# A change to a kernel

A Trainium2 kernel in raw Bass. Each change is traced through the code before it is run; then its result is given, and at the end why.

## The inputs

The reference program's inputs, by name, type and shape:

~~~text
x: float32 [128, 64, 256]
cond_1024: float32 [128, 256]
L0_cond_norm1_g: float32 [256]
L0_cond_norm1_b: float32 [256]
L0_cond_Wq: float32 [256, 256]
L0_cond_Wk: float32 [256, 256]
L0_cond_Wv: float32 [256, 256]
L0_cond_Wo: float32 [256, 256]
L0_cond_norm2_g: float32 [256]
L0_cond_norm2_b: float32 [256]
L0_cond_W1: float32 [256, 1024]
L0_cond_W2: float32 [1024, 256]
L0_cond_ada_W: float32 [256, 1536]
L0_cond_ada_b: float32 [1536]
~~~

## The kernel

This version passes the check below. Parts that the changes do not touch are left out, as marked.

~~~python
from contextlib import ExitStack
import numpy as np
import concourse.bass as bass
from concourse import mybir
F32 = mybir.dt.float32
F16 = mybir.dt.float16
ALU = mybir.AluOpType
ACT = mybir.ActivationFunctionType
AX_X = mybir.AxisListType.X
P = 128
B, N, C = 128, 64, 256
H, D = 16, 16
F = 4 * C
KT = C // P
GB = 8
G = B // GB
T = 4
I = P // GB
GT = GB * N
J = H // 2
JK = J // KT
BP = GB // 2
FU = F // P
D1 = D + 1
EPS = 1e-5
W_SCALE = 64.0
V_SCALE = 4.0
X_SCALE = 16.0
QK_SCALE = 4.0
ROPE_SCALE = QK_SCALE / (W_SCALE * X_SCALE)
EXP_SCALE = D ** -0.5 / (QK_SCALE * QK_SCALE)
MAX_SCALE = QK_SCALE * QK_SCALE
O_SCALE = V_SCALE * X_SCALE
GATE1_SCALE = 1.0 / (O_SCALE * W_SCALE)
GATE2_SCALE = 1.0 / W_SCALE
GELU_SCALE = 1.0 / (W_SCALE * X_SCALE)
def build(nc, x, cond, g1, b1, wq, wk, wv, wo, g2, b2, w1, w2, ada_w, ada_b, rope, out):
    ctx = ExitStack()
    with ctx:
        def sb(name, shape, dt):
            return ctx.enter_context(nc.sbuf_tensor(name, shape, dt))
        def psum(name, shape, dt):
            return ctx.enter_context(nc.psum_tensor(name, shape, dt))
        def sem(name):
            return ctx.enter_context(nc.semaphore(name))
        x_g = x.rearrange("(g b) (i t) c -> g (b i) (t c)", b=GB, t=T)
        out_g = out.rearrange("(g b) (i t) c -> g (b i) (t c)", b=GB, t=T)
        mod_dram = nc.dram_tensor("mod_scratch", (B, 6, C), F32).ap()
# ... lines 49 to 73 left out
        n1_32 = sb("n1_32", [P, T, C], F32)
        n1_16 = sb("n1_16", [P, T, 2, C], F16)
# ... lines 76 to 118 left out
        def mod_row(s):
            return stage_mod[:, s] if s < 4 else stage_mod2[:, s - 4]
# ... lines 121 to 157 left out
        ln1_done = sem("ln1_done")
        ln1_hi = sem("ln1_hi")
        ln1_lo = sem("ln1_lo")
# ... lines 161 to 170 left out
        n1_out = sem("n1_out")
        n2_out = sem("n2_out")
# ... lines 173 to 192 left out
        exp_done = sem("exp_done")
# ... lines 194 to 199 left out
        o_lo = sem("o_lo")
# ... lines 201 to 213 left out
        def is_first(g):
            return isinstance(g, int) and g == 0
        def tok_v(q):
            return ps_tok[(q + q // 2) % 2]
        def tok_wo(t):
            return ps_tok[(t + 1) % 2]
        def tok_mlp(t):
            return ps_tok[t % 2]
        def gated_wo(t):
            return gated[:, (t + 1) % 2]
        def gated_mlp(t):
            return gated[:, t % 2]
        STACK_COUNT = 16 * 2 * J
        @block.sync
        def _(sp):
# ... lines 229 to 242 left out
            def load_mod(dst, g, s0, s1, done):
                sp.wait_ge(mod_stored, 16)
                src = mod_g[g][:, s0:s1, :].rearrange("b s c -> b (s c)")
                rows = src.unsqueeze(1).to_broadcast([GB, I, (s1 - s0) * C])
                sp.dma_start(dst.rearrange("p s c -> p (s c)"), rows).then_inc(done, 16)
            def restack(i):
                for part, done, ready in ((0, hi_stacked, qk_hi), (1, lo_stacked, qk_lo)):
                    for qk, src, stack, block_of in ((0, q_16, q_stack, (0, 2)), (1, k_16, k_stack, (0, 1))):
                        for kt in range(KT):
                            sp.wait_ge(ready, i * 8 + 4 * qk + 2 * kt + 2)
                            if part == qk == kt == 0 and not is_first(i):
                                sp.wait_ge(st_ps, i * GB)
                            row = 32 * block_of[part]
                            for j in range(JK):
                                sp.dma_start(stack[row:row + 32, JK * kt + j],
                                             src[32 * j:32 * j + 32, kt, part]).then_inc(done, 16)
            def restack_v(i):
                sp.wait_ge(v_hi, i * BP + BP)
                sp.wait_ge(v_lo, i * BP + BP)
                for a in range(2):
                    for b in range(2):
                        src = v_16[N * b:N * b + N, :, a].rearrange("m q h j e -> m q (h j e)")
                        dst = v_diag[N * a:N * a + N, b:GB:2, a].rearrange("m q h j e -> m q (h j e)")
                        sp.dma_start(dst, src).then_inc(v_stacked, 16)
            def stack_max(i, half):
                sp.wait_ge(smaxT_done, i * BP + 2 * half + 2)
                cols = slice(half * 2 * P, half * 2 * P + 2 * P)
                for a in range(2):
                    src = smaxT[a:H:2, cols]
                    sp.dma_start(q_stack[96 + a:97 + a, :, cols], src).then_inc(smax_stacked[half], 16)
            def iteration(i, project, attend, mlp2, norm_next):
                if attend:
                    if not is_first(i - 1):
                        sp.wait_ge(mid_done, (i - 1) * T)
                        sp.wait_ge(ln2_done, (i - 1) * T)
                        sp.wait_ge(mod_stored, 16)
                    sp.dma_start(x_res[:].rearrange("p t c -> p (t c)"), x_g[i - 1]).then_inc(x_res_loaded, 16)
                    load_mod(mod2[:], i - 1, 2, 5, mod2_loaded)
                if mlp2:
                    if not is_first(i - 2):
                        sp.wait_ge(gated2, (i - 2) * T)
                    load_mod(mod3[:], i - 2, 5, 6, mod3_loaded)
                if norm_next:
                    sp.wait_ge(ln1_done, i * T + T)
                    sp.wait_ge(mod_stored, 16)
                    sp.dma_start(x_in[:].rearrange("p t c -> p (t c)"), x_g[i + 1]).then_inc(x_loaded, 16)
                    load_mod(mod1[:], i + 1, 0, 2, mod1_loaded)
                if attend:
                    stack_max(i - 1, 0)
                    stack_max(i - 1, 1)
                if project:
                    restack(i)
                    if not is_first(i):
                        sp.wait_ge(pv_ps, i * BP)
                    restack_v(i)
                if mlp2:
                    sp.wait_ge(out_done, (i - 1) * T)
                    sp.wait_ge(mod_stored, 16)
                    sp.dma_start(out_g[i - 2], out_sb[:].rearrange("p t c -> p (t c)")).then_inc(stored, 16)
                if attend:
                    sp.wait_ge(mid_done, i * T)
                    sp.dma_start(x_late[:], x_mid[:]).then_inc(x_late_copied, 16)
# ... lines 305 to 317 left out
        def _(pool):
# ... lines 319 to 333 left out
            pool.affine_select(out=k_sel, in_=k_sel, compare_op=ALU.not_equal, fill=-MAX_SCALE, base=0,
                               pattern=[[0, J * GB], [-1, 2], [0, N]], channel_multiplier=1).then_inc(selector, 1)
            pool.wait_ge(selector, 1)
            def norm_rstd(k, g, var, done):
                pool.wait_ge(var, g + 1)
                pool.tensor_tensor(rstd[:, k], var_eps[:, k], minus_half[:], ALU.pow).then_inc(done, 1)
            def norm_lo(g, n32, n16, hi, lo):
                for t in range(T):
                    pool.wait_ge(hi, g * T + t + 1)
                    pool.tensor_tensor(n16[:, t, 1], n32[:, t], n16[:, t, 0], ALU.subtract).then_inc(lo, 1)
            def rotary_sum(i, c):
                pool.wait_ge(rope_half, i * 8 + 2 * c + 2)
                if c >= 2 or not is_first(i):
                    pool.wait_ge(qk_lo, i * 8 + 2 * c - 2)
                pool.tensor_tensor(qk_32[:, c % 2], rope_c[:, c % 2], rope_s[:, c % 2], ALU.add).then_inc(rope_sum, 1)
            def q_low(i, c):
                pool.wait_ge(qk_hi, i * 8 + 2 * c + 2)
                if c == 0 and not is_first(i):
                    pool.wait_ge(lo_stacked, i * STACK_COUNT)
                pool.tensor_tensor(q_16[:, c, 1], qk_32[:, c % 2], q_16[:, c, 0], ALU.subtract).then_inc(qk_lo, 2)
            def o_low(g, q):
                pool.wait_ge(o_hi, g * BP + q + 1)
                pool.tensor_tensor(o_16[:, q, 1], o_32[:, q % 2], o_16[:, q, 0], ALU.subtract).then_inc(o_lo, 1)
            def p_low(g, b):
                pool.wait_ge(p_hi, g * GB + b + 1)
                pool.tensor_tensor(p_16[:, b % 4, 1], p_32[:, b % 4], p_16[:, b % 4, 0], ALU.subtract).then_inc(p_lo[1], 1)
            def h_low(g, u):
                pool.wait_ge(h_hi, g * FU + u + 1)
                pool.tensor_tensor(h_16[:, u, 1], h_32[:, u % 3], h_16[:, u, 0], ALU.subtract).then_inc(h_lo[1], 1)
            def residual_2(g, t):
                pool.wait_ge(gated2, g * T + t + 1)
                if t == 0:
                    pool.wait_ge(x_late_copied, g * 16 + 16)
                    if not is_first(g):
                        pool.wait_ge(stored, g * 16)
                pool.tensor_tensor(out_sb[:, t], gated_mlp(t), x_late[:, t], ALU.add).then_inc(out_done, 1)
            def iteration(i, project, attend, mlp2, norm_next):
                if project:
                    rotary_sum(i, 0)
                    q_low(i, 0)
                    rotary_sum(i, 1)
                    q_low(i, 1)
                    rotary_sum(i, 2)
                if norm_next:
                    norm_rstd(0, i + 1, ln1_var, ln1_rstd)
                if attend:
                    p_low(i - 1, 1)
                    p_low(i - 1, 3)
                    o_low(i - 1, 0)
                if project:
                    rotary_sum(i, 3)
                if attend:
                    p_low(i - 1, 5)
                    o_low(i - 1, 1)
                    p_low(i - 1, 7)
                    o_low(i - 1, 2)
                if mlp2:
                    residual_2(i - 2, 0)
                if attend:
                    o_low(i - 1, 3)
                    for t in range(T):
                        pool.wait_ge(gated1, (i - 1) * T + t + 1)
                        if t == 0:
                            pool.wait_ge(x_res_loaded, i * 16)
                            if not is_first(i - 1):
                                pool.wait_ge(x_late_copied, (i - 1) * 16)
                        pool.tensor_tensor(x_mid[:, t], gated_wo(t), x_res[:, t], ALU.add).then_inc(mid_done, 1)
                    norm_rstd(1, i - 1, ln2_var, ln2_rstd)
                    if mlp2:
                        residual_2(i - 2, 1)
                if norm_next:
                    norm_lo(i + 1, n1_32, n1_16, ln1_hi, ln1_lo)
                if attend:
                    norm_lo(i - 1, n2_32, n2_16, ln2_hi, ln2_lo)
                elif mlp2:
                    residual_2(i - 2, 1)
                if mlp2:
                    residual_2(i - 2, 2)
                    residual_2(i - 2, 3)
                if attend:
                    for u in range(1, FU, 2):
                        h_low(i - 1, u)
            norm_rstd(0, 0, ln1_var, ln1_rstd)
            norm_lo(0, n1_32, n1_16, ln1_hi, ln1_lo)
            iteration(0, True, False, False, True)
            iteration(1, True, True, False, True)
            iteration(2, True, True, True, True)
            with pool.Fori(3, G - 1) as i:
                iteration(i, True, True, True, True)
            iteration(G - 1, True, True, True, False)
            iteration(G, False, True, True, False)
            iteration(G + 1, False, False, True, False)
        @block.scalar
        def _(act):
            act.wait_ge(cond_in, 16)
            act.activation(cond_e, cond_sb, ACT.Exp, scale=-1.0).then_inc(cond_exp, 1)
            act.wait_ge(condT_ps, 1)
# ... lines 431 to 442 left out
            act.activation(w_2[:, 0], stage_w2, ACT.Copy, scale=W_SCALE).then_inc(w_hi, 1)
            def norm_hi(g, n32, n16, done, hi):
                for t in range(T):
                    act.wait_ge(done, g * T + t + 1)
                    act.activation(n16[:, t, 0], n32[:, t], ACT.Copy).then_inc(hi, 1)
            def q_k_high(i, c):
                act.wait_ge(rope_sum, i * 4 + c + 1)
                if c == 0 and not is_first(i):
                    act.wait_ge(hi_stacked, i * STACK_COUNT)
                    act.wait_ge(lo_stacked, i * STACK_COUNT)
                if c < 2:
                    act.activation(q_16[:, c, 0], qk_32[:, c % 2], ACT.Copy).then_inc(qk_hi, 2)
                else:
                    for a in range(2):
                        act.activation(k_16[:, c - 2, 0, :, a], qk_32[:, c % 2].rearrange("p (b n) -> p b n", n=N),
                                       ACT.Identity, scale=parity[:, a:a + 1]).then_inc(qk_hi, 1)
            def v_high(i, q):
                act.wait_ge(v_ps, i * BP + q + 1)
                if q == 0 and not is_first(i):
                    act.wait_ge(v_stacked, i * 64)
                act.activation(v_16[:, q, :, 0, :, 0:D], tok_v(q).rearrange("p (a j r) -> p a j r", a=2, r=D),
                               ACT.Copy).then_inc(v_hi, 1)
            def max_out(g, q):
                act.wait_ge(smaxT_ps, g * BP + q + 1)
                if q == 0 and not is_first(g):
                    for half in range(2):
                        act.wait_ge(smax_stacked[half], g * 32)
                act.activation(smaxT[:, q * P:q * P + P], ps_smaxT[q % 2], ACT.Copy,
                               scale=1.0 / MAX_SCALE).then_inc(smaxT_done, 1)
            def soft_exp(g, b):
                act.wait_ge(st_ps, g * GB + b + 1)
                if b >= 4 or not is_first(g):
                    act.wait_ge(p_lo[b % 2], g * BP + b // 2 - 1)
                act.activation(p_32[:, b % 4], ps_score[b % 2][:], ACT.Exp, scale=EXP_SCALE).then_inc(exp_done, 1)
            def p_high(g, b):
                act.wait_ge(exp_done, g * GB + b + 1)
                if b % 2 == 0 and (b >= 4 or not is_first(g)):
                    act.wait_ge(pv_ps, g * BP + b // 2 - 1)
                act.activation(p_16[:, b % 4, 0], p_32[:, b % 4], ACT.Copy).then_inc(p_hi, 1)
            def load_table(func):
                act.activation(table_probe[:], parity[:, 0:1], func).then_inc(table_loaded, 1)
            def n1_copy_out(g, t):
                act.wait_ge(n1_turned, g * T + t + 1)
                dst = n1T[:].rearrange("p h k (b t i) -> p (h k) b t i", t=T, i=I)[:, :, :, t]
                act.activation(dst, ps_turn[t % 2].rearrange("p h k (b i) -> p (h k) b i", i=I),
                               ACT.Copy).then_inc(n1_out, 1)
            def gelu(g, u):
                act.wait_ge(h_ps, g * FU + u + 1)
                if u == 0 and not is_first(g):
                    for n in range(2):
                        act.wait_ge(h_lo[n], g * (FU // 2))
                elif u >= 3:
                    act.wait_ge(h_lo[(u - 3) % 2], g * (FU // 2) + (u - 3) // 2 + 1)
                act.activation(h_32[:, u % 3], ps_proj[u % 2][:], ACT.Gelu, scale=GELU_SCALE).then_inc(gelu_done, 1)
            def h_high(g, u):
                act.wait_ge(gelu_done, g * FU + u + 1)
                if u == 0 and not is_first(g):
                    act.wait_ge(mlp_ps, g * T)
                act.activation(h_16[:, u, 0], h_32[:, u % 3], ACT.Copy).then_inc(h_hi, 1)
            def o_high(g, q):
                act.wait_ge(o_done, g * BP + q + 1)
                act.activation(o_16[:, q, 0], o_32[:, q % 2], ACT.Copy).then_inc(o_hi, 1)
            def iteration(i, project, attend, mlp2, norm_next):
                g = i - 1
                def softmax_pair(b):
                    if attend:
                        soft_exp(g, b)
                        soft_exp(g, b + 1)
                        p_high(g, b)
                        p_high(g, b + 1)
                if project:
                    q_k_high(i, 0)
                if attend:
                    max_out(g, 0)
                    max_out(g, 1)
                if project:
                    q_k_high(i, 1)
                if attend:
                    max_out(g, 2)
                    max_out(g, 3)
                softmax_pair(0)
                if project:
                    q_k_high(i, 2)
                softmax_pair(2)
                if project:
                    v_high(i, 0)
                if attend:
                    o_high(g, 0)
                    soft_exp(g, 4)
                    soft_exp(g, 5)
                if project:
                    q_k_high(i, 3)
                if attend:
                    p_high(g, 4)
                    p_high(g, 5)
                if project:
                    v_high(i, 1)
                softmax_pair(6)
                if attend:
                    o_high(g, 1)
                    o_high(g, 2)
                    o_high(g, 3)
                if project:
                    v_high(i, 2)
                if attend:
                    for q in range(BP):
                        act.wait_ge(o_turned, g * BP + q + 1)
                        for b in range(2):
                            src = ps_turn[q % 2].rearrange("p h k (b t i) -> p (h k) b t i", b=2, i=I)[:, :, b]
                            dst = oT[:].rearrange("p h k (t b i) -> p (h k) b t i", t=T, i=I)[:, :, 2 * q + b]
                            act.activation(dst, src, ACT.Copy).then_inc(o_part if b == 0 else o_out, 1)
                if project:
                    v_high(i, 3)
                if norm_next:
                    norm_hi(i + 1, n1_32, n1_16, ln1_done, ln1_hi)
                if attend:
                    load_table(ACT.Gelu)
                    norm_hi(g, n2_32, n2_16, ln2_done, ln2_hi)
                if norm_next:
                    n1_copy_out(i + 1, 0)
                    n1_copy_out(i + 1, 1)
                if attend:
                    for t in range(T):
                        act.wait_ge(n2_turned, g * T + t + 1)
                        act.activation(n2T[:, :, :, t * P:t * P + P].rearrange("p h k n -> p (h k) n"),
                                       ps_turn[t % 2].rearrange("p h k n -> p (h k) n"), ACT.Copy).then_inc(n2_out, 1)
                if norm_next:
                    n1_copy_out(i + 1, 2)
                    n1_copy_out(i + 1, 3)
                if attend:
                    gelu(g, 0)
                    for u in range(1, FU):
                        gelu(g, u)
                        h_high(g, u - 1)
                    h_high(g, FU - 1)
                    if project:
                        load_table(ACT.Exp)
            norm_hi(0, n1_32, n1_16, ln1_done, ln1_hi)
            for t in range(T):
                n1_copy_out(0, t)
            iteration(0, True, False, False, True)
            iteration(1, True, True, False, True)
            iteration(2, True, True, True, True)
            with act.Fori(3, G - 1) as i:
                iteration(i, True, True, True, True)
            iteration(G - 1, True, True, True, False)
            iteration(G, False, True, True, False)
            iteration(G + 1, False, False, True, False)
        @block.vector
        def _(dve):
            dve.wait_ge(cond_exp, 1)
            dve.tensor_scalar(cond_e, cond_e, 1.0, None, ALU.add).then_inc(cond_step, 1)
            dve.wait_ge(cond_step, 1)
# ... lines 596 to 598 left out
            def norm_stats(k, g, src, in_done, in_count, stats_done, var_done):
                for t in range(T):
                    if not (isinstance(in_count[t], int) and in_count[t] == 0):
                        dve.wait_ge(in_done, in_count[t])
                    dve.bn_stats(stats[:, k, t], src[:, t]).then_inc(stats_done, 1)
                dve.wait_ge(stats_done, g * (2 * T + 1) + T)
                dve.memset(var_eps[:, k], EPS).then_inc(stats_done, 1)
                for t in range(T):
                    dve.bn_aggr(moments[:, k, t], stats[:, k, t]).then_inc(stats_done, 1)
                dve.wait_ge(stats_done, g * (2 * T + 1) + 2 * T + 1)
                dve.tensor_tensor(var_eps[:, k], moments[:, k, :, 1], var_eps[:, k], ALU.add).then_inc(var_done, 1)
            def norm_factor(k, g, src, mod, m0, n32, factor):
                for t in range(T):
                    dve.scalar_tensor_tensor(n32[:, t], src[:, t], moments[:, k, t, 0:1], mod[:, m0],
                                             ALU.subtract, ALU.mult).then_inc(factor, 1)
            def norm_shift(k, g, mod, m0, n32, factor, rstd_done, done):
                dve.wait_ge(rstd_done, g + 1)
                for t in range(T):
                    dve.wait_ge(factor, g * T + t + 1)
                    dve.scalar_tensor_tensor(n32[:, t], n32[:, t], rstd[:, k, t:t + 1], mod[:, m0 + 1],
                                             ALU.mult, ALU.add).then_inc(done, 1)
            def norm1_stats(g):
                norm_stats(0, g, x_in, x_loaded, [g * 16 + 16, 0, 0, 0], ln1_stats, ln1_var)
            def norm1_factor(g):
                dve.wait_ge(mod1_loaded, g * 16 + 16)
                if not is_first(g):
                    dve.wait_ge(ln1_lo, g * T)
                norm_factor(0, g, x_in, mod1, 0, n1_32, ln1_factor)
            def norm1_shift(g):
                norm_shift(0, g, mod1, 0, n1_32, ln1_factor, ln1_rstd, ln1_done)
            dve.wait_ge(ada_in, 16 * 6)
            for n, ps in enumerate((ps_proj[0], ps_proj[1], ps_score[1])):
                dve.wait_ge(mod_ps, n + 1)
                dve.tensor_tensor(stage_mod[:, 2 * n:2 * n + 2] if n < 2 else stage_mod2, ps[:].rearrange("p (s c) -> p s c", s=2),
                                  ada_b_sb[:, 2 * n:2 * n + 2], ALU.add).then_inc(mod_step, 1)
            dve.wait_ge(mod_step, 3)
# ... lines 635 to 645 left out
            def low(dst, src, hi, scale, count):
                dve.wait_ge(w_hi, count)
                dve.scalar_tensor_tensor(dst, src, scale, hi, ALU.mult, ALU.subtract).then_inc(w_lo, 1)
# ... lines 649 to 658 left out
            for dst, src in ((w_o, stage_qkvo[:, 3]), (w_1, stage_w1), (w_2, stage_w2)):
                count += 1
                low(dst[:, 1], src, dst[:, 0], W_SCALE, count)
                if dst is w_o:
# ... lines 663 to 670 left out
                    norm1_factor(0)
                    norm1_shift(0)
            dve.wait_ge(rope_in, 16)
            def rotary(i, u):
                c = u // 2
                dve.wait_ge(qk_ps, i * 8 + u + 1)
                if c >= 2 or not is_first(i):
                    dve.wait_ge(rope_sum, i * 4 + c - 1)
                dst = (rope_c if u % 2 == 0 else rope_s)[:, c % 2].rearrange("p (b n) -> p b n", b=GB)
                dve.tensor_tensor(dst, ps_proj[u % 2][:].rearrange("p (b n) -> p b n", b=GB),
                                  rope_sb[:, u % 2].unsqueeze(1).to_broadcast([P, GB, N]), ALU.mult).then_inc(rope_half, 1)
            def k_low(i, c):
                dve.wait_ge(qk_hi, i * 8 + 2 * c + 2)
                for a in range(2):
                    dve.scalar_tensor_tensor(k_16[:, c - 2, 1, :, a], qk_32[:, c % 2].rearrange("p (b n) -> p b n", n=N),
                                             parity[:, a:a + 1], k_16[:, c - 2, 0, :, a], ALU.mult,
                                             ALU.subtract).then_inc(qk_lo, 1)
            def v_low(i, q):
                dve.wait_ge(v_hi, i * BP + q + 1)
                dve.tensor_tensor(v_16[:, q, :, 1, :, 0:D], tok_v(q).rearrange("p (a j r) -> p a j r", a=2, r=D),
                                  v_16[:, q, :, 0, :, 0:D], ALU.subtract).then_inc(v_lo, 1)
            def h_low(g, u):
                dve.wait_ge(h_hi, g * FU + u + 1)
                dve.tensor_tensor(h_16[:, u, 1], h_32[:, u % 3], h_16[:, u, 0], ALU.subtract).then_inc(h_lo[0], 1)
            def score_max(g, s):
                dve.wait_ge(s_ps, g * 8 + s + 1)
                dve.tensor_reduce(smax[:, s // 2, J * (s % 2):J * (s % 2) + J],
                                  ps_score[s % 2][:].rearrange("p (h m) -> p h m", m=N), AX_X, ALU.max).then_inc(smax_done, 1)
            def p_low(g, b):
                dve.wait_ge(p_hi, g * GB + b + 1)
                dve.tensor_tensor(p_16[:, b % 4, 1], p_32[:, b % 4], p_16[:, b % 4, 0], ALU.subtract).then_inc(p_lo[0], 1)
            def attn_out(g, q):
                pv = pv_out[q % 2]
                dve.wait_ge(pv_ps, g * BP + q + 1)
                dve.reciprocal(rsum[:, q], pv[:, :, D]).then_inc(rsum_done, 1)
                dve.wait_ge(rsum_done, g * BP + q + 1)
                if q >= 2 or not is_first(g):
                    dve.wait_ge(o_lo, g * BP + q - 1)
                dve.tensor_tensor(o_32[:, q % 2].rearrange("p (h r) -> p h r", r=D), pv[:, :, 0:D],
                                  rsum[:, q].unsqueeze(2).to_broadcast([P, H, D]), ALU.mult).then_inc(o_done, 1)
            def gate_1(g, t, mlp2):
                dve.wait_ge(attn_ps, g * T + t + 1)
                if t == 0:
                    dve.wait_ge(mod2_loaded, g * 16 + 16)
                if t == 0 and mlp2 and not is_first(g - 1):
                    dve.wait_ge(out_done, (g - 1) * T)
                elif t == 1 and mlp2:
                    dve.wait_ge(out_done, (g - 1) * T + 1)
                elif t >= 2:
                    dve.wait_ge(mid_done, g * T + t - 1)
                dve.tensor_tensor(gated_wo(t), tok_wo(t), mod2[:, 0], ALU.mult).then_inc(gated1, 1)
            def gate_2(g, t, attend):
                dve.wait_ge(mlp_ps, g * T + t + 1)
                if t == 0:
                    dve.wait_ge(mod3_loaded, g * 16 + 16)
                if t == 0 and not is_first(g):
                    dve.wait_ge(out_done, g * T)
                if t == 0:
                    dve.wait_ge(mid_done, (g + 1) * T)
                elif t in (1, 2) and attend:
                    dve.wait_ge(mid_done, (g + 1) * T + t + 2)
                elif t >= 2:
                    dve.wait_ge(out_done, g * T + t - 1)
                dve.tensor_tensor(gated_mlp(t), tok_mlp(t), mod3[:, 0], ALU.mult).then_inc(gated2, 1)
            def double_high(i, stack, row, first):
                if first:
                    dve.wait_ge(hi_stacked, (i + 1) * STACK_COUNT)
                view = stack[:].rearrange("p j n -> p (j n)") if stack is q_stack else \
                    stack[:].rearrange("p j b a n -> p (j b a n)")
                dve.tensor_copy(view[row:row + 32], view[0:32]).then_inc(hi_doubled, 1)
            def iteration(i, project, attend, mlp2, norm_next):
                g = i - 1
                def p_lows(*bs):
                    if attend:
                        for b in bs:
                            p_low(g, b)
                def out(*qs):
                    if attend:
                        for q in qs:
                            attn_out(g, q)
                for n in range(4):
                    if attend:
                        score_max(g, 2 * n)
                        score_max(g, 2 * n + 1)
                    if project:
                        rotary(i, n)
                if project:
                    rotary(i, 4)
                if norm_next:
                    norm1_stats(i + 1)
                if project:
                    rotary(i, 5)
                p_lows(0)
                if project:
                    rotary(i, 6)
                p_lows(2)
                if project:
                    v_low(i, 0)
                    k_low(i, 2)
                    rotary(i, 7)
                out(0)
                if norm_next:
                    norm1_factor(i + 1)
                p_lows(4)
                out(1)
                if project:
                    v_low(i, 1)
                p_lows(6)
                if mlp2:
                    gate_2(i - 2, 0, attend)
                out(2, 3)
                if project:
                    v_low(i, 2)
                    k_low(i, 3)
                if norm_next:
                    norm1_shift(i + 1)
                if project:
                    v_low(i, 3)
                if attend:
                    for t in range(T):
                        gate_1(g, t, mlp2)
                    norm_stats(1, g, x_mid, mid_done, [g * T + t + 1 for t in range(T)], ln2_stats, ln2_var)
                    if not is_first(g):
                        dve.wait_ge(ln2_lo, g * T)
                    norm_factor(1, g, x_mid, mod2, 1, n2_32, ln2_factor)
                if mlp2:
                    gate_2(i - 2, 1, attend)
                if attend:
                    norm_shift(1, g, mod2, 1, n2_32, ln2_factor, ln2_rstd, ln2_done)
                if mlp2:
                    gate_2(i - 2, 2, attend)
                    gate_2(i - 2, 3, attend)
                if project:
                    double_high(i, q_stack, 32, True)
                    double_high(i, k_stack, 64, False)
                if attend:
                    for u in range(0, FU, 2):
                        h_low(g, u)
            iteration(0, True, False, False, True)
            iteration(1, True, True, False, True)
            iteration(2, True, True, True, True)
            with dve.Fori(3, G - 1) as i:
                iteration(i, True, True, True, True)
            iteration(G - 1, True, True, True, False)
            iteration(G, False, True, True, False)
            iteration(G + 1, False, False, True, False)
        @block.tensor
        def _(pe):
            PARTS = ((0, 0), (0, 1), (1, 0))
            pe.wait_ge(ident_done, 2)
            pe.wait_ge(cond_step, 3)
            for kt in range(KT):
                mm = pe.transpose(ps_score[0][:, kt * P:kt * P + P], cond_s[:, kt * P:kt * P + P], ident32[:])
            mm.then_inc(condT_ps, 1)
            pe.wait_ge(condT_done, 1)
            pe.wait_ge(ada_in, 16 * 6)
            for n, ps in enumerate((ps_proj[0], ps_proj[1], ps_score[1])):
                for kt in range(KT):
                    mm = pe.matmul(ps[:], condT[:, kt], stage_ada[:, kt, n * 512:n * 512 + 512],
                                   start=(kt == 0), stop=(kt == KT - 1))
                mm.then_inc(mod_ps, 1)
# ... lines 832 to 834 left out
            def turn(t, src, done):
                for part in range(2):
                    for kt in range(KT):
                        mm = pe.transpose(ps_turn[t % 2][:, part, kt], src[:, part, kt * P:kt * P + P], ident16[:])
                mm.then_inc(done, 1)
            def qk_unit(i, u):
                c, rot = u // 2, u % 2
                if u >= 2:
                    pe.wait_ge(rope_half, i * 8 + u - 1)
                elif u == 0 and not is_first(i) and not is_first(i - 1):
                    pe.wait_ge(gelu_done, (i - 1) * FU)
                w = w_qk[:, :, 2 * (c // 2) + rot, :, (c % 2) * P:(c % 2) * P + P]
                for n, (a, b) in enumerate(PARTS):
                    for kt in range(KT):
                        mm = pe.matmul(ps_proj[u % 2][:], w[:, a, kt], n1T[:, b, kt],
                                       start=(n == 0 and kt == 0), stop=(n == 2 and kt == KT - 1))
                mm.then_inc(qk_ps, 1)
            def v_unit(i, q, mlp2):
                if q == 2:
                    pe.wait_ge(v_lo, i * BP + 2)
                elif q == 3:
                    if mlp2:
                        pe.wait_ge(gated2, (i - 2) * T + 1)
                    else:
                        pe.wait_ge(v_lo, i * BP + 1)
                elif q == 0 and not is_first(i) and not is_first(i - 1):
                    pe.wait_ge(gated1, (i - 1) * T)
                    if mlp2 and not is_first(i - 2):
                        pe.wait_ge(gated2, (i - 2) * T)
                for n, (a, b) in enumerate(PARTS):
                    for kt in range(KT):
                        mm = pe.matmul(tok_v(q), n1T[:, a, kt, q * P:q * P + P], w_v[:, b, kt],
                                       start=(n == 0 and kt == 0), stop=(n == 2 and kt == KT - 1))
                mm.then_inc(v_ps, 1)
            def mlp1_unit(g, u, project):
                if u >= 2:
                    pe.wait_ge(gelu_done, g * FU + u - 1)
                elif u == 0:
                    pe.wait_ge(n2_out, g * T + T)
                    if project:
                        pe.wait_ge(rope_half, (g + 2) * 8)
                for n, (a, b) in enumerate(PARTS):
                    for kt in range(KT):
                        mm = pe.matmul(ps_proj[u % 2][:], w_1[:, a, kt, u * P:u * P + P], n2T[:, b, kt],
                                       start=(n == 0 and kt == 0), stop=(n == 2 and kt == KT - 1))
                mm.then_inc(h_ps, 1)
            def mlp2_tile(g, t, project, attend):
                if t == 0:
                    if project:
                        pe.wait_ge(v_lo, (g + 2) * BP + 1)
                    else:
                        pe.wait_ge(gated1, (g + 1) * T)
                        pe.wait_ge(gated2, g * T)
                    for n in range(2):
                        pe.wait_ge(h_lo[n], (g + 1) * (FU // 2))
                elif t == 3 or not attend:
                    if t >= 2:
                        pe.wait_ge(gated2, g * T + t - 1)
                else:
                    pe.wait_ge(gated1, (g + 1) * T + t + 2)
                for u in range(FU):
                    for n, (a, b) in enumerate(PARTS):
                        mm = pe.matmul(tok_mlp(t), h_16[:, u, a, t * P:t * P + P], w_2[:, b, u],
                                       start=(u == 0 and n == 0), stop=(u == FU - 1 and n == 2))
                mm.then_inc(mlp_ps, 1)
            def score_unit(g, s, project):
# ... lines 901 to 913 left out
            def max_turn(g, q):
                pe.wait_ge(smax_done, g * 8 + 2 * q + 2)
                if q >= 2:
                    pe.wait_ge(smaxT_done, g * BP + q - 1)
                elif q == 0 and not is_first(g):
                    pe.wait_ge(o_done, g * BP)
                pe.transpose(ps_smaxT[q % 2], smax[:, q], ident32[:]).then_inc(smaxT_ps, 1)
            def softmax_unit(g, b):
                if b >= 2:
                    pe.wait_ge(exp_done, g * GB + b - 1)
                elif b == 0:
                    pe.wait_ge(smax_done, g * 8 + 8)
                if b % 4 == 0:
                    pe.wait_ge(smax_stacked[b // 4], g * 32 + 32)
                cols = slice(N * b, N * b + N)
                for j in range(J):
                    mm = pe.matmul(ps_score[b % 2][:, N * j:N * j + N], k_stack[0:98, j, b].rearrange("p a n -> p (a n)"),
                                   q_stack[0:98, j, cols], start=True, stop=True)
                mm.then_inc(st_ps, 1)
            def pv_unit(g, q):
                pe.wait_ge(p_lo[0], g * BP + q + 1)
                pe.wait_ge(p_lo[1], g * BP + q + 1)
                if q >= 2:
                    pe.wait_ge(o_done, g * BP + q - 1)
                elif q == 0:
                    pe.wait_ge(v_stacked, g * 64 + 64)
                    pe.wait_ge(smaxT_done, g * BP + BP)
# ... lines 941 to 946 left out
                mm.then_inc(pv_ps, 1)
            def wo_unit(g, t, project, mlp2):
                if t == 0:
                    pe.wait_ge(o_out, g * BP + BP)
                    if project:
                        pe.wait_ge(v_lo, (g + 2) * BP - 1)
                elif t == 1 and project:
                    pe.wait_ge(v_lo, (g + 2) * BP)
                elif t == 1:
                    pe.wait_ge(gated2, (g - 1) * T + 1)
                elif t >= 2:
                    pe.wait_ge(gated1, g * T + t - 1)
                for n, (a, b) in enumerate(PARTS):
                    for kt in range(KT):
                        mm = pe.matmul(tok_wo(t), oT[:, a, kt, t * P:t * P + P], w_o[:, b, kt],
                                       start=(n == 0 and kt == 0), stop=(n == 2 and kt == KT - 1))
                mm.then_inc(attn_ps, 1)
            def iteration(i, project, attend, mlp2, norm_next):
                g = i - 1
                def qk(u):
                    if project:
                        qk_unit(i, u)
                def vv(*qs):
                    if project:
                        for q in qs:
                            v_unit(i, q, mlp2)
                def scores(*ss):
                    if attend:
                        for s in ss:
                            score_unit(g, s, project)
                def maxima(*qs):
                    if attend:
                        for q in qs:
                            max_turn(g, q)
                def soft(*bs):
                    if attend:
                        for b in bs:
                            softmax_unit(g, b)
                def pv(q):
                    if attend:
                        pv_unit(g, q)
                def mlp2_tiles(*ts):
                    if mlp2:
                        for t in ts:
                            mlp2_tile(i - 2, t, project, attend)
                def turn_o(*qs):
                    if attend:
                        for q in qs:
                            if q >= 2:
                                pe.wait_ge(o_out, g * BP + q - 1)
                            pe.wait_ge(o_lo, g * BP + q + 1)
                            turn(q, o_16[:, q], o_turned)
                def turn_n1(*ts):
                    if norm_next:
                        for t in ts:
                            if t >= 2 and attend:
                                pe.wait_ge(n2_out, g * T + t + 1)
                            elif t >= 2:
                                pe.wait_ge(n1_out, (i + 1) * T + t - 1)
                            pe.wait_ge(ln1_lo, (i + 1) * T + t + 1)
                            turn(t, n1_16[:, t], n1_turned)
                def turn_n2(*ts):
                    if attend:
                        for t in ts:
                            if t >= 2:
                                pe.wait_ge(n2_out, g * T + t - 1)
                            elif norm_next:
                                pe.wait_ge(n1_out, (i + 1) * T + t + 1)
                            pe.wait_ge(ln2_lo, g * T + t + 1)
                            turn(t, n2_16[:, t], n2_turned)
                if project:
                    pe.wait_ge(n1_out, i * T + T)
                scores(0, 1)
                qk(0)
                scores(2, 3)
                qk(1)
                scores(4, 5)
                qk(2)
                maxima(0, 1)
                scores(6, 7)
                qk(3)
                qk(4)
                maxima(2, 3)
                qk(5)
                soft(0, 1)
                qk(6)
                soft(2, 3)
                vv(0)
                qk(7)
                pv(0)
                soft(4, 5)
                vv(1)
                pv(1)
                soft(6, 7)
                mlp2_tiles(0)
                pv(2)
                pv(3)
                vv(2)
                turn_o(0, 1, 2, 3)
                vv(3)
                if attend:
                    for t in range(T):
                        wo_unit(g, t, project, mlp2)
                mlp2_tiles(1, 2, 3)
                turn_n1(0, 1)
                turn_n2(0, 1, 2, 3)
                turn_n1(2, 3)
                if attend:
                    for u in range(FU):
                        mlp1_unit(g, u, project)
            for t in range(T):
                if t >= 2:
                    pe.wait_ge(n1_out, t - 1)
                pe.wait_ge(ln1_lo, t + 1)
                turn(t, n1_16[:, t], n1_turned)
            iteration(0, True, False, False, True)
            iteration(1, True, True, False, True)
            iteration(2, True, True, True, True)
            with pe.Fori(3, G - 1) as i:
                iteration(i, True, True, True, True)
            iteration(G - 1, True, True, True, False)
            iteration(G, False, True, True, False)
            iteration(G + 1, False, False, True, False)
_INS = ['x', 'cond_1024', 'L0_cond_norm1_g', 'L0_cond_norm1_b', 'L0_cond_Wq', 'L0_cond_Wk', 'L0_cond_Wv',
        'L0_cond_Wo', 'L0_cond_norm2_g', 'L0_cond_norm2_b', 'L0_cond_W1', 'L0_cond_W2', 'L0_cond_ada_W',
        'L0_cond_ada_b']
def rope_table():
    dim = np.arange(P) % D
    inv_freq = (1.0 / 10000.0 ** (np.arange(0, D, 2, dtype=np.float32) / D)).astype(np.float32)
    t, i = np.meshgrid(np.arange(T), np.arange(I), indexing="ij")
    pos = (T * i + t).reshape(-1).astype(np.float32)
    angle = (pos[None, :] * inv_freq[dim % (D // 2)][:, None]).astype(np.float32)
    sign = np.where(dim < D // 2, -1.0, 1.0).astype(np.float32)[:, None]
    table = np.stack([np.cos(angle), sign * np.sin(angle)], axis=1) * ROPE_SCALE
    head = np.arange(P) // D
    parity = np.stack([head % 2 == 0, head % 2 == 1], axis=1)
    return np.ascontiguousarray(np.concatenate([table.reshape(P, 2 * N), parity], axis=1).astype(np.float32))
def kernel(**inputs):
# ... lines 1085 to 1089 left out
    for name in _INS + ["rope"]:
        a = rope_table() if name == "rope" else np.ascontiguousarray(inputs[name])
        arrays[f"in_{name}_dram"] = a
        args.append(nc.dram_tensor(f"in_{name}_dram", a.shape, _mybir.dt.from_np(a.dtype), kind="ExternalInput").ap())
    args.append(nc.dram_tensor("out_0_dram", (B, N, C), F32, kind="ExternalOutput").ap())
# ... lines 1095 to 1098 left out
~~~

## The check

Each version is built for the chip and then run in the instruction-level simulator with its race detector on. The run must end, and the outputs must be finite and agree with the reference within bounds. A version can fail by a data race, a semaphore race, a deadlock, NaN or inf, wrong values, a read of memory that it has not written, or a refusal by the build. The simulator fills memory that was never written with NaN and refuses most reads of bytes that still belong to an earlier tile.

## Change 1, to the kernel above

~~~diff
--- before.py
+++ after.py
@@ -374,18 +374,22 @@
                     rotary_sum(i, 1)
                     q_low(i, 1)
                     rotary_sum(i, 2)
+                if attend:
+                    p_low(i - 1, 1)
                 if norm_next:
                     norm_rstd(0, i + 1, ln1_var, ln1_rstd)
                 if attend:
-                    p_low(i - 1, 1)
                     p_low(i - 1, 3)
+                if project:
+                    rotary_sum(i, 3)
+                if attend:
                     o_low(i - 1, 0)
-                if project:
-                    rotary_sum(i, 3)
-                if attend:
                     p_low(i - 1, 5)
+                    p_low(i - 1, 7)
                     o_low(i - 1, 1)
-                    p_low(i - 1, 7)
+                if norm_next:
+                    norm_lo(i + 1, n1_32, n1_16, ln1_hi, ln1_lo)
+                if attend:
                     o_low(i - 1, 2)
                 if mlp2:
                     residual_2(i - 2, 0)
@@ -401,9 +405,6 @@
                     norm_rstd(1, i - 1, ln2_var, ln2_rstd)
                     if mlp2:
                         residual_2(i - 2, 1)
-                if norm_next:
-                    norm_lo(i + 1, n1_32, n1_16, ln1_hi, ln1_lo)
-                if attend:
                     norm_lo(i - 1, n2_32, n2_16, ln2_hi, ln2_lo)
                 elif mlp2:
                     residual_2(i - 2, 1)
@@ -521,25 +522,29 @@
                     max_out(g, 2)
                     max_out(g, 3)
                 softmax_pair(0)
+                if attend:
+                    soft_exp(g, 2)
+                    soft_exp(g, 3)
                 if project:
                     q_k_high(i, 2)
-                softmax_pair(2)
+                if attend:
+                    p_high(g, 2)
+                    p_high(g, 3)
                 if project:
                     v_high(i, 0)
+                softmax_pair(4)
                 if attend:
                     o_high(g, 0)
-                    soft_exp(g, 4)
-                    soft_exp(g, 5)
-                if project:
-                    q_k_high(i, 3)
-                if attend:
-                    p_high(g, 4)
-                    p_high(g, 5)
                 if project:
                     v_high(i, 1)
                 softmax_pair(6)
+                if project:
+                    q_k_high(i, 3)
                 if attend:
                     o_high(g, 1)
+                if norm_next:
+                    norm_hi(i + 1, n1_32, n1_16, ln1_done, ln1_hi)
+                if attend:
                     o_high(g, 2)
                     o_high(g, 3)
                 if project:
@@ -553,22 +558,17 @@
                             act.activation(dst, src, ACT.Copy).then_inc(o_part if b == 0 else o_out, 1)
                 if project:
                     v_high(i, 3)
+                if attend:
+                    load_table(ACT.Gelu)
                 if norm_next:
-                    norm_hi(i + 1, n1_32, n1_16, ln1_done, ln1_hi)
-                if attend:
-                    load_table(ACT.Gelu)
+                    for t in range(T):
+                        n1_copy_out(i + 1, t)
+                if attend:
                     norm_hi(g, n2_32, n2_16, ln2_done, ln2_hi)
-                if norm_next:
-                    n1_copy_out(i + 1, 0)
-                    n1_copy_out(i + 1, 1)
-                if attend:
                     for t in range(T):
                         act.wait_ge(n2_turned, g * T + t + 1)
                         act.activation(n2T[:, :, :, t * P:t * P + P].rearrange("p h k n -> p (h k) n"),
                                        ps_turn[t % 2].rearrange("p h k n -> p (h k) n"), ACT.Copy).then_inc(n2_out, 1)
-                if norm_next:
-                    n1_copy_out(i + 1, 2)
-                    n1_copy_out(i + 1, 3)
                 if attend:
                     gelu(g, 0)
                     for u in range(1, FU):
@@ -752,6 +752,8 @@
                     if attend:
                         score_max(g, 2 * n)
                         score_max(g, 2 * n + 1)
+                    if n == 0 and mlp2:
+                        h_low(i - 2, FU - 2)
                     if project:
                         rotary(i, n)
                 if project:
@@ -771,6 +773,7 @@
                 out(0)
                 if norm_next:
                     norm1_factor(i + 1)
+                    norm1_shift(i + 1)
                 p_lows(4)
                 out(1)
                 if project:
@@ -782,8 +785,6 @@
                 if project:
                     v_low(i, 2)
                     k_low(i, 3)
-                if norm_next:
-                    norm1_shift(i + 1)
                 if project:
                     v_low(i, 3)
                 if attend:
@@ -804,7 +805,7 @@
                     double_high(i, q_stack, 32, True)
                     double_high(i, k_stack, 64, False)
                 if attend:
-                    for u in range(0, FU, 2):
+                    for u in range(0, FU - 2, 2):
                         h_low(g, u)
             iteration(0, True, False, False, True)
             iteration(1, True, True, False, True)
@@ -999,9 +1000,7 @@
                 def turn_n1(*ts):
                     if norm_next:
                         for t in ts:
-                            if t >= 2 and attend:
-                                pe.wait_ge(n2_out, g * T + t + 1)
-                            elif t >= 2:
+                            if t >= 2:
                                 pe.wait_ge(n1_out, (i + 1) * T + t - 1)
                             pe.wait_ge(ln1_lo, (i + 1) * T + t + 1)
                             turn(t, n1_16[:, t], n1_turned)
@@ -1011,7 +1010,7 @@
                             if t >= 2:
                                 pe.wait_ge(n2_out, g * T + t - 1)
                             elif norm_next:
-                                pe.wait_ge(n1_out, (i + 1) * T + t + 1)
+                                pe.wait_ge(n1_out, (i + 1) * T + t + 3)
                             pe.wait_ge(ln2_lo, g * T + t + 1)
                             turn(t, n2_16[:, t], n2_turned)
                 if project:
@@ -1040,17 +1039,21 @@
                 soft(6, 7)
                 mlp2_tiles(0)
                 pv(2)
+                turn_o(0)
                 pv(3)
+                turn_o(1)
                 vv(2)
-                turn_o(0, 1, 2, 3)
+                turn_o(2)
                 vv(3)
+                turn_o(3)
                 if attend:
                     for t in range(T):
                         wo_unit(g, t, project, mlp2)
-                mlp2_tiles(1, 2, 3)
                 turn_n1(0, 1)
+                mlp2_tiles(1)
+                turn_n1(2, 3)
+                mlp2_tiles(2, 3)
                 turn_n2(0, 1, 2, 3)
-                turn_n1(2, 3)
                 if attend:
                     for u in range(FU):
                         mlp1_unit(g, u, project)
~~~

### Trace

1. Hunks in order.
- Pool: `p_low(i - 1, 1)` goes before `norm_rstd(0, ...)`; `rotary_sum(i, 3)` before `o_low(0)`; `p_low(7)` before `o_low(1)`; `norm_lo(i + 1, n1...)` between `o_low(1)` and `o_low(2)` (n1_16, ln1_hi, ln1_lo).
- Pool: the old `norm_lo` block leaves, and the `elif mlp2` stays with `if attend`.
- Scalar: exps 2 and 3 come before `q_k_high(i, 2)`, pair 4 whole, `q_k_high(i, 3)` after pair 6, and `norm_hi(i + 1)` after `o_high(g, 1)`.
- Scalar: all four `n1_copy_out` come before `norm_hi(g, n2...)` (n1T, ps_turn).
- Vector: `h_low(i - 2, FU - 2)` moves into the next iteration; `norm1_shift` follows `norm1_factor`; the last loop stops at u=4.
- Tensor: waits in `turn_n1` and `turn_n2` change; `turn_o` is interleaved with pv and v; `turn_n1` goes among the mlp2 tiles, `turn_n2` last.

2. Is each h_low done once? FU=8, so iteration i does u=0,2,4 of g=i-1, and iteration i+1 does u=6 of (i+1)-2=i-1. Iteration 1 starts g=0 and iteration 2 (`mlp2` True) finishes it; iteration G+1=17 finishes g=15 with attend False, since the call is outside `if attend`. h_lo[0] gains 4 per group in order.

3. Who needs the late u=6? `gelu(g, 7)` waits h_lo[0] at 4g+3, met by u=4. The next `gelu(g+1, 0)` waits 4(g+1), met near the start of the vector iteration. `mlp2_tile(i-2, 0)` waits (i-1)*4 on both h_lo; the vector queue reaches h_low after two score maxima. It waits h_hi (i-2)*8+7, from the scalar queue's previous iteration, which needs h_ps and earlier h_lo and mlp_ps counts. Slot h_32[0] (6%3) is rewritten only by a gelu behind the u==0 wait. No cycle, no overwrite.

4. Scalar start, middle trip i=5, g=4. exp 2 needs st_ps 35 from `soft(2, 3)`, after `qk(6)`, which waits rope_half 45, i.e. `rotary(5, 4)`. That rotary needs rope_sum 21, supplied by `rotary_sum(5, 0)`. So `q_k_high(5, 2)` is not needed first. It waits rope_sum 23, and Pool's `rotary_sum(5, 2)` needs rope_half 46 and qk_lo 42, both independent of p_high 2. p_32 slots 2 and 3 are guarded by p_lo >= 16 on each parity.

5. Could `rotary_sum(i, 3)` starve Pool's p_low(5)? It needs rope_half 48, `rotary(5, 7)`, behind `v_low(5, 0)` and `k_low(5, 2)`. Those need v_hi 21 and qk_hi 46, issued by the scalar queue before pair 4. qk(7) is before pv(0) on the tensor queue. The slot wait qk_lo 44 protects qk_32[1]. `soft_exp(4)` and `(5)` need p_lo 17, from p_low 0 and 1; `p_high(4)` needs pv_ps 17, from pv(0). Pair 6 needs p_lo 18, from p_low 2 and 3, both ahead of the places in question.

6. Early norm. `norm1_shift(6)` waits ln1_rstd 7. Pool computes it after p_low(1), with ln1_var supplied by `norm1_stats(6)` before rotary(5). p_low(1) needs p_hi 34, from scalar pair 0. n1_32 is rewritten only after ln1_lo 24, which implies both old reads. n1_16 is rewritten by `norm_hi`, but that queue has already waited n1_turned for group 5, so the transposes of it are complete. Pool follows ln1_hi.

7. Does norm_lo ahead of o_low(2) block attention? It needs ln1_hi 25..28; `norm_hi` sits after `o_high(g, 1)`. That needs o_done 18, and out(1) needs pv_ps 18. out(3) waits o_lo 18, supplied by o_low(1), which precedes norm_lo. It drains, then o_low(2) needs o_hi 19, after norm_hi. Consistent order on the two queues.

8. Tensor middle. pv(2) waits p_lo 19, from p_low 4 and 5; p_low(5) sits after o_low(0), whose o_hi 17 follows pair 4. turn_o(0) waits o_lo 17. pv(3) needs p_low 6 and 7, with p_low(7) ahead of o_low(1). turn_o(1) waits o_lo 18, and `o_high(1)` needs `q_k_high(3)`, rope_sum 24, already covered.

9. Interleaving turn_o with v. turn_o(2) waits o_out 17. The scalar copy loop stands behind `v_high(i, 2)`, which waits v_ps 23. Tensor order is turn_o(1), vv(2), turn_o(2), so v_ps 23 comes first. Before that loop the scalar queue also does o_high(3): out(3) needs pv(3), already issued. turn_o(3) waits o_out 18 and o_lo 20; Pool's o_low(3) is behind `residual_2(3, 0)`, needing gated2 13. Vector gate_2(3, 0) follows mlp2_tiles(0), which is before pv(2). vv(3) waits the same 13. v_high(3), behind the copy loop, is required only by wo_unit(1).

10. ps_turn reuse. turn_n1(0,1) have no slot wait, but wo_unit(0) waited o_out 20, so turn_o(2,3) are read. turn_n1(2) waits n1_out 25, and (3) waits 26. turn_n2(0) waits n1_out 24+0+3=27, copy of tile 2; turn_n2(1) waits 28, copy of tile 3. turn_n2(2,3) wait n2_out 17, 18. The next iteration's first turn_o is behind mlp1's n2_out 20. In iteration 0 the n1_out 4 wait covers the initial turns; in i=15 without norm_next the o_out wait covers. The removed n2_out wait belonged to the old order.

11. Do n1 copies before n2 work close a loop? turn_n1(2) is behind mlp2_tiles(1), which waits gated1 19, gate_1(4, 2), whose mid_done 17 comes from Pool after o_low(3). No n2 step is involved. mlp2 tile 3 waits gated2 14, gate_2(3, 1); that needs norm_stats and the previous group's ln2_lo 16. Then ln2_lo 17 comes after residual_2(3, 1), and turn_n2 is last. n1T is overwritten after n1_turned, behind all qk and v matmuls, and the TensorE page of the Trainium skill says matmuls complete in program order.

12. PSUM bank sharing: the layout is left out. `turn_o(0)` now runs while pv outputs are read. Could they share bytes? The earlier order also let turn_o(0), waiting only o_lo for q=0, precede attn_out(2)'s read of pv_out[0], so shared bytes would already have raced; the byte-overlap question is answered by that. A tok/turn bank shared by different bytes cannot be excluded from the printed lines. In both versions a turn may overlap a gate's tok read.

13. Tail: iteration 16 has no project; turn_o and the scalar loop pair up without v. Iteration 17 runs h_low, mlp2 tiles, gates and the `elif` residual_2(15, 1). score_unit, part of pv_unit and kernel are left out; no visible edge into them is reversed. No operand or allocation is new.

14. Weighing: no fault found. The riskiest new access is turn_n2 writing ps_turn after turn_n1(2,3), closed by `pe.wait_ge(n1_out, (i + 1) * T + t + 3)`; next is the deferred h_low, closed by the h_lo[0] waits. The forecast is a pass, with residual risk in unseen bank layout.

Verdict before the run: it passes the check (chance of passing: 90 in 100).

### Result

The version failed with a data race.

~~~text
PsumBankConflict: PSUM bank conflict (core 0): PE WRITE(ps_score0) and the earlier Activation READ(ps_score0) both use PSUM bank 4, partitions 0-31, and nothing orders them: the earlier instruction is Activation instruction #59 and engine PE is only synchronized with Activation instructions through #57.
Prior Instruction I-1111 : ACT Activation wait:S[p_lo0]>=2 out=[dt.float32@p_32_set+1024:[[2048, 128], [1, 512]]] in=[dt.float32@ps_score0_set:[[512, 128], [1, 512]], 0, 0.015625, 0] func=ActivationFunctionType.Exp  update:S[exp_done]++1
Current Instruction I-3485 :  PE Matmult wait:S[o_lo]>=1 out=[dt.float16@ps_score0_set:[[1024, 128], [1, 128]]] in=[dt.float16@ident16_set:[[128, 128], [1, 128]], dt.float16@o_16_set:[[2048, 128], [1, 128]]] start_tensor_calc=True stop_tensor_calc=True is_transpose=True tile_size=(128, 128) tile_position=(0, 0) 
~~~

## Trying a fix

The message has PE write `ps_score0` as float16, waiting o_lo >= 1: a transpose of `turn_o(0)` with g=0, so `ps_turn[0]` lies in the bank of `ps_score[0]`, bank 4. The earlier Activation read waits p_lo0 >= 2, and 6//2-1 = 2, so it is `soft_exp(0, 6)`. The change puts `turn_o(0)` before `pv(3)`. `pv(2)` waits for p_lo 3 on both parities, so only lows 0 to 5, and o_lo 1 follows `pv(0)`; neither implies exp 6. Formerly `pv(3)` supplied that, through p_low 6. A repair needs exp_done at g*8+7 before `turn_o(0)`. A wait there keeps the interleaving. `turn_o(1)` still follows `pv(3)`, whose p_low 7 implies exp 7; the n1 and n2 turns come later.

~~~diff
--- before.py
+++ after.py
@@ -996,4 +996,6 @@
                             if q >= 2:
                                 pe.wait_ge(o_out, g * BP + q - 1)
+                            elif q == 0:
+                                pe.wait_ge(exp_done, g * GB + 7)
                             pe.wait_ge(o_lo, g * BP + q + 1)
                             turn(q, o_16[:, q], o_turned)
~~~

The seventh exp of the group is complete at g*8+7, so bank 4 has no reader left when the transpose starts. Exp 6 needs only `soft(6, 7)`, `vv(1)`, `pv(0)` and earlier lows, all issued before `turn_o(0)`, so the wait closes no cycle; exp 7's increment follows on the same queue. The other moved turns have slot waits. Remaining risk is a second conflict, hidden so far, through the left-out bank layout or `score_unit`. Chance of passing: 87 in 100.

The patched version passed the check.

The pass bears out that this one read needed ordering, and the wait cures the fault; it was not run on a chip. `turn_o(0)` stays before `pv(3)` and gives up its overlap with exp 6 and with `v_high(i, 1)`, which stands between `o_high(g, 0)` and exp 6 on the scalar queue. The forecast's "The other moved turns have slot waits" is false for `turn_n1(0, 1)`, which lean on `wo_unit(0)` and, in iteration 0, on the n1_out wait at the iteration's start. Its "needs only" is too narrow: `o_high(g, 0)` and `q_k_high(i, 2)` also stand ahead of exp 6.

## Why change 1 failed

The rule that decides the case comes from the message: a TensorE write and an Activation read of one PSUM bank and quadrant must be ordered. Before the change every `turn_o` stood behind the waits of `pv(3)`. On a chip the fault could do harm (not run): the Trainium skill's page on PSUM says that such a pair in one bank and quadrant raises `PSUM_COLLISION` and spoils data, and the transpose can overwrite scores 6 before they are read.

The trace in hindsight. Step 12 went wrong. It asked only about pv and tok banks for "`turn_o(0)` now runs while pv outputs are read", and never about the scores. Step 8 gave `turn_o(0)` its o_lo wait without asking what `pv(3)` had protected.

The printed code pointed to the bank. The missing waits between alternate units make ps_proj, ps_score, ps_tok and pv_out two banks each. The missing waits between neighbouring units of different tensors keep these apart, eight banks in all, so `ps_turn` must share. In the passing kernel pv_out is excluded by the reads in `attn_out(2)` and `attn_out(3)`, which nothing orders before `turn_o(0)` and `turn_o(1)`. ps_proj is excluded because `mlp1_unit` waits n2_out while n1 copies 2 and 3 come later. ps_tok is excluded because `turn_o` follows `vv(2)` and `mlp2_tiles(0)` with no wait on their readers. Only ps_score is left.

Step 12's remark that a shared tok/turn bank cannot be excluded from the printed lines is also false. Its next sentence, that a turn may overlap a gate's tok read in both versions, is true of time. The checker goes by bank and quadrant, not by bytes, so that overlap in the passing kernel rules the sharing out.

Step 14 then named `turn_n2` as the riskiest new access, when it was `turn_o(0)`. Step 9 is also wrong, without effect on the result, that `v_high(3)` is required only by `wo_unit(1)`: `restack_v` waits v_hi and v_lo at i * BP + BP, and the vector queue's `gate_1` calls stand behind `v_low(i, 3)`.

To carry over. When a PSUM write is moved ahead of another unit on the tensor queue, list what that unit's waits had ordered for every tensor that may share the bank, and count the eight banks to find which tensors must share.
